# Starting the second aggregation's first gathers before the last two table tiles are stored, with a count-matrix correction on the TensorEngine

A Trainium2 kernel in raw Bass, reviewed for correctness before it was run.

## The reference

~~~python
import numpy as np
import jax
import jax.numpy as jnp
def _softmax(x, axis=-1):
    return jax.nn.softmax(x, axis=axis)
def _gelu(x):
    return jax.nn.gelu(x, approximate=True)
def _silu(x):
    return jax.nn.silu(x)
def _sigmoid(x):
    return jax.nn.sigmoid(x)
def _layernorm(x, axis=-1, eps=1e-05):
    m = jnp.mean(x, axis=axis, keepdims=True)
    v = jnp.var(x, axis=axis, keepdims=True)
    return (x - m) / jnp.sqrt(v + eps)
def _scatter_add(tgt, idx, src, axis=0):
    return tgt.at[idx].add(src)
def _segment_sum(src, seg, n):
    return jax.ops.segment_sum(src, seg, n)
kernel_name = 'mk_gnn_preln_d2_gnn_r8_c30648'
def setup_inputs(seed: int=0):
    np.random.seed(seed)
    _w = jnp.asarray
    def _rec_inputs():
        import jax
        import jax.numpy as jnp
        _gk = jax.random.key(seed)
        x = -0.0003713 + 1 * jax.random.normal(jax.random.fold_in(_gk, 1), (12500, 256), jnp.float32)
        src = jax.random.randint(jax.random.fold_in(_gk, 2), (200000,), 0, 12500, jnp.int32)
        dst = jax.random.randint(jax.random.fold_in(_gk, 3), (200000,), 0, 12500, jnp.int32)
        _o = jnp.argsort(dst, stable=True)
        src = src[_o]
        dst = dst[_o]
        return (x, src, dst)
    x, src, dst = _rec_inputs()
    def _L0_gnn_setup():
        import jax, jax.numpy as jnp
        import numpy as np
        N_NODES = 6250
        N_EDGES = 100000
        D_IN = 256
        D_H = 256
        def _gcn_conv(x, W, b, src, dst, n):
            h = x @ W
            ones = jnp.ones(src.shape[0], dtype=x.dtype)
            deg = jax.ops.segment_sum(ones, dst, num_segments=n)
            dinv = jnp.where(deg > 0, jax.lax.rsqrt(deg), 0.0)
            norm = dinv[src] * dinv[dst]
            msgs = h[src] * norm[:, None]
            out = jax.ops.segment_sum(msgs, dst, num_segments=n)
            return out + b
        key = jax.random.key(seed)
        ks = jax.random.split(key, 10)
        s = 1.0 / np.sqrt(D_H)
        x = jax.random.normal(ks[0], (N_NODES, D_IN), dtype=jnp.float32)
        edge_index = jax.random.randint(ks[1], (2, N_EDGES), 0, N_NODES, dtype=jnp.int64)
        return {'x': x, 'edge_index': edge_index, 'W_pre': jax.random.normal(ks[2], (D_IN, D_H), dtype=jnp.float32) * s, 'b_pre': jnp.zeros((D_H,), dtype=jnp.float32), 'W1': jax.random.normal(ks[3], (D_H, D_H), dtype=jnp.float32) * s, 'b1': jnp.zeros((D_H,), dtype=jnp.float32), 'W2': jax.random.normal(ks[4], (D_H, D_H), dtype=jnp.float32) * s, 'b2': jnp.zeros((D_H,), dtype=jnp.float32), 'W_post': jax.random.normal(ks[5], (D_H, D_H), dtype=jnp.float32) * s, 'b_post': jnp.zeros((D_H,), dtype=jnp.float32)}
    _L0_gnn_all = _L0_gnn_setup()
    _L0_gnn_in = {k: v for k, v in _L0_gnn_all.items() if k in ('W_pre', 'b_pre', 'W1', 'b1', 'W2', 'b2', 'W_post', 'b_post')}
    del _L0_gnn_all
    def _L1_gnn_setup():
        import jax, jax.numpy as jnp
        import numpy as np
        N, IN_CH, HEADS, OUT_CH, E = (6250, 256, 4, 64, 100000)
        key = jax.random.key(seed)
        k1, k2, k3, k4, k5 = jax.random.split(key, 5)
        x = jax.random.normal(k1, (N, IN_CH), dtype=jnp.float32)
        edge_index = jax.random.randint(k2, (2, E), 0, N, dtype=jnp.int64)
        bw = float(np.sqrt(6.0 / (IN_CH + HEADS * OUT_CH)))
        ba = float(np.sqrt(6.0 / (HEADS + OUT_CH)))
        weight = jax.random.uniform(k3, (IN_CH, HEADS * OUT_CH), jnp.float32, -bw, bw)
        attn_l = jax.random.uniform(k4, (HEADS, OUT_CH), jnp.float32, -ba, ba)
        attn_r = jax.random.uniform(k5, (HEADS, OUT_CH), jnp.float32, -ba, ba)
        return {'x': x, 'edge_index': edge_index, 'weight': weight, 'attn_l': attn_l, 'attn_r': attn_r}
    _L1_gnn_all = _L1_gnn_setup()
    _L1_gnn_in = {k: v for k, v in _L1_gnn_all.items() if k in ('weight', 'attn_l', 'attn_r')}
    del _L1_gnn_all
    return {'x': x, 'src': src, 'dst': dst, 'L0_gnn_W_pre': _L0_gnn_in['W_pre'], 'L0_gnn_b_pre': _L0_gnn_in['b_pre'], 'L0_gnn_W1': _L0_gnn_in['W1'], 'L0_gnn_b1': _L0_gnn_in['b1'], 'L0_gnn_W2': _L0_gnn_in['W2'], 'L0_gnn_b2': _L0_gnn_in['b2'], 'L0_gnn_W_post': _L0_gnn_in['W_post'], 'L0_gnn_b_post': _L0_gnn_in['b_post'], 'L1_gnn_weight': _L1_gnn_in['weight'], 'L1_gnn_attn_l': _L1_gnn_in['attn_l'], 'L1_gnn_attn_r': _L1_gnn_in['attn_r']}
def reference(x, src, dst, L0_gnn_W_pre, L0_gnn_b_pre, L0_gnn_W1, L0_gnn_b1, L0_gnn_W2, L0_gnn_b2, L0_gnn_W_post, L0_gnn_b_post, L1_gnn_weight, L1_gnn_attn_l, L1_gnn_attn_r):
    import jax
    import jax.numpy as jnp
    def _L0_gnn_ref(x, edge_index, W_pre, b_pre, W1, b1, W2, b2, W_post, b_post):
        import jax, jax.numpy as jnp
        import numpy as np
        N_NODES = 6250
        N_EDGES = 100000
        D_IN = 256
        D_H = 256
        def _gcn_conv(x, W, b, src, dst, n):
            h = x @ W
            ones = jnp.ones(src.shape[0], dtype=x.dtype)
            deg = jax.ops.segment_sum(ones, dst, num_segments=n)
            dinv = jnp.where(deg > 0, jax.lax.rsqrt(deg), 0.0)
            norm = dinv[src] * dinv[dst]
            msgs = h[src] * norm[:, None]
            out = jax.ops.segment_sum(msgs, dst, num_segments=n)
            return out + b
        n = x.shape[0]
        loops = jnp.arange(n, dtype=edge_index.dtype)
        src = jnp.concatenate([edge_index[0], loops])
        dst = jnp.concatenate([edge_index[1], loops])
        h = x @ W_pre + b_pre
        h = _gcn_conv(h, W1, b1, src, dst, n)
        h = jax.nn.relu(h)
        h = _gcn_conv(h, W2, b2, src, dst, n)
        h = jax.nn.relu(h)
        y = h @ W_post + b_post
        return y
    def _L1_gnn_ref(x, edge_index, weight, attn_l, attn_r):
        import jax, jax.numpy as jnp
        import numpy as np
        N, IN_CH, HEADS, OUT_CH, E = (6250, 256, 4, 64, 100000)
        heads, out_ch = attn_l.shape
        n = x.shape[0]
        xt = jnp.matmul(x, weight).reshape(-1, heads, out_ch)
        row, col = (edge_index[0], edge_index[1])
        alpha_l = jnp.einsum('ehd,hd->eh', xt[row], attn_l)
        alpha_r = jnp.einsum('ehd,hd->eh', xt[col], attn_r)
        alpha = jax.nn.softmax(jax.nn.leaky_relu(alpha_l + alpha_r, 0.01), axis=1)
        tmp = jnp.einsum('nh,nhd->nd', alpha[:n], xt[col[:n]])
        out = jnp.broadcast_to(tmp[:, None, :], (n, heads, out_ch))
        return out.reshape(n, heads * out_ch)
    edge_index = jnp.stack([src, dst])
    h = jnp.maximum(_layernorm(x, axis=-1), 0.0)
    x = x + _L0_gnn_ref(h, edge_index, L0_gnn_W_pre, L0_gnn_b_pre, L0_gnn_W1, L0_gnn_b1, L0_gnn_W2, L0_gnn_b2, L0_gnn_W_post, L0_gnn_b_post)
    h = jnp.maximum(_layernorm(x, axis=-1), 0.0)
    x = x + _L1_gnn_ref(h, edge_index, L1_gnn_weight, L1_gnn_attn_l, L1_gnn_attn_r)
    return x
_drawn_inputs = setup_inputs
def setup_inputs(seed=0):
    import zlib
    import numpy as np
    out = dict(_drawn_inputs(seed))
    spreads = {'L0_gnn_b_pre': (0.0, 0.1),
     'L0_gnn_b1': (0.0, 0.1),
     'L0_gnn_b2': (0.0, 0.1),
     'L0_gnn_b_post': (0.0, 0.1)}
    factors = {}
    for name, (base, spread) in spreads.items():
        noise = np.random.default_rng([zlib.crc32(name.encode()), seed]).standard_normal(out[name].shape)
        drawn = base * np.exp(spread * noise) if base else spread * noise
        out[name] = jnp.asarray(drawn.astype(out[name].dtype))
    for name, factor in factors.items():
        out[name] = (out[name] * factor).astype(out[name].dtype)
    return out
~~~

## The kernel before

This version passed the check below.

Parts that the change does not touch are left out, as marked.

~~~python
import concourse.bass as bass
from concourse import mybir
from contextlib import ExitStack
F32 = mybir.dt.float32
BF16 = mybir.dt.bfloat16
I32 = mybir.dt.int32
ALU = mybir.AluOpType
ACT = mybir.ActivationFunctionType
AX = mybir.AxisListType
P = 128
CPG = 8
WIN = 80
LOW = 32
QUART = 8
UNITS = 7
BR = 4
HALF = 1
GPI = 2 * HALF
CPH = CPG * HALF
CPI = 2 * CPH
RING = 4
PORTIONS = 6
SLOTS = PORTIONS * CPG
AR = 8
XR = 2
OB = 4
FB = 7
EPS = 1e-5
SLOPE = 0.01
def ceil(a, b):
    return -(-a // b)
def build_gnn(nc, x, src, dst, W_pre, b_pre, W1, b1, W2, b2, W_post, b_post, weight, attn_l,
              attn_r, out):
    N, D = x.shape
    E = src.shape[0]
    HEADS, DH = attn_l.shape
    KH = D // P
    TILES = ceil(N, P)
    LAST = N - (TILES - 1) * P
    NP = TILES * P
    ITERS = ceil(E, CPI * P)
    CHUNKS = ITERS * CPI
    GROUPS = ITERS * GPI
    HALVES = ITERS * 2
    FULL = E // P
    REST = E % P
    RAW = ceil(CHUNKS, P)
    XW = D + HEADS
    BATCHES = TILES // FB
    TOP = NP - WIN
    W = D + 4
    GT = 2 * FB
    NG = TILES // GT
    XB = min(7, BATCHES - 1)
    HT = TILES // 2
    SUMS = 3
    EC = TILES
    EH = ceil(EC, CPH)
    KT = min(max((EH - 1) // 2 - (EH % 2), 0), TILES - 2) + 2
    PICK = KT + 5
    PARTS = [(b * FB, FB) for b in range(BATCHES - 1)] + [(TILES - FB, 4), (TILES - 3, 3)]
    assert E >= NP and KT < PICK and PICK + EH <= TILES - 2
    assert TILES % (2 * FB) == 0 and ITERS == TILES and KH == 2 and HEADS * DH == D and CPG == CPH
    assert TILES % GT == 0 and NG >= 3 and RAW * P >= CHUNKS and GROUPS <= 512 and XR <= FB
    tab1 = nc.dram_tensor("tab1", (NP, W), F32).ap()
    tab2 = nc.dram_tensor("tab2", (NP, D), F32).ap()
    xres = nc.dram_tensor("xres", (NP, D), F32).ap()
    xtab = nc.dram_tensor("xtab", (NP, XW), F32).ap()
    ltab = nc.dram_tensor("ltab", (NP, HEADS), F32).ap()
    dscr = nc.dram_tensor("dscr", (TILES, P), F32).ap()
    dst_row = dst.rearrange("(a e) -> a e", a=1)
    with ExitStack() as ctx:
        def sb(name, shape, dt=F32):
            return ctx.enter_context(nc.sbuf_tensor(name, shape, dt))
        def sem(name):
            return ctx.enter_context(nc.semaphore(name))
        acc = sb("acc", [P, AR, W])
        idx = sb("idx", [P, CHUNKS + CPI], I32)
# ... lines 79 to 83 left out
        BIG = SLOTS * W + EC * P + P
# ... lines 85 to 94 left out
        stage = sb("stage", [P, 1], I32)
        Wc = sb("Wc", [P, KH, D])
        W2s = sb("W2s", [P, KH, D])
        Wp = sb("Wp", [P, KH, D])
        Wx = sb("Wx", [P, KH, D + 2 * HEADS])
        bc_row = sb("bc_row", [1, D])
        bp_bc = sb("bp_bc", [P, D])
        b1_c = sb("b1_c", [P, KH])
        b2_bc = sb("b2_bc", [P, D])
        xin = sb("xin", [P, 2, FB, D])
        h = sb("h", [P, D])
        hT = sb("hT", [P, KH, P])
        lcol = sb("lcol", [P, TILES, HEADS])
        lsrc = sb("lsrc", [P, EC, HEADS])
        ldst = sb("ldst", [P, EH * CPH, HEADS])
        ends = sb("ends", [P, EH, HEADS])
        tsb = sb("tsb", [P, 2, D])
        dcol_i = sb("dcol_i", [P, 1], I32)
        dcol = sb("dcol", [P, 2])
        xinF = xin[:, :, :, :].rearrange("p b t d -> p (b t d)")
        X1 = XR * D
        tmp = xinF[:, X1:X1 + 2 * W].rearrange("p (b d) -> p b d", b=2)
        X2 = X1 + 2 * W
        z = xinF[:, X2:X2 + D].rearrange("p (k n) -> p k n", k=KH)
        zc = xinF[:, X2 + D:X2 + 2 * D].rearrange("p (k n) -> p k n", k=KH)
        sd_row = xinF[0:1, X2 + 2 * D:X2 + 2 * D + P]
        X3 = X2 + 2 * D + P
        kept = xinF[:, X3:X3 + KT * XW].rearrange("p (t w) -> p t w", t=KT)
        xo = xinF[:, X3:X3 + D + 2 * HEADS]
        assert X3 + KT * XW <= 2 * FB * D and XW >= D + HEADS
        h_last = tmp[:, 0, 0:D]
        hT_last = tsb[:, :, :].rearrange("p t (k n) -> p t k n", k=KH)
        stats = sb("stats", [P, 2, 6])
        mv = sb("mv", [P, 2, 2])
        rs = sb("rs", [P, 4, 2])
        nrm = sb("nrm", [P, 2, 2])
        flag_i = sb("flag_i", [1, 1], I32)
        Gf = big[:, :]
        G = big[:, 0:SLOTS * W].rearrange("p (j d) -> p j d", d=W)
        selT = big[:, SLOTS * W:SLOTS * W + EC * P].rearrange("p (c e) -> p c e", c=EC)
        GG = big[:, 0:(HT + 1) * W].rearrange("p (j d) -> p j d", d=W)
        comb = big[:, 0:EH * D].rearrange("p (m d) -> p m d", m=EH)
        obr = big[:, EH * D:EH * D + OB * FB * D].rearrange("p (q f d) -> p q f d", q=OB, f=FB)
# ... lines 138 to 144 left out
        RW = RAW * P
        GC = CPH * (4 * FB + 1)
        def part(at, n):
            return Gf[:, at:at + n]
        xb = part(0, XB * FB * W).rearrange("p (b t w) -> p b t w", b=XB, t=FB)
# ... lines 150 to 168 left out
        BW = LOW * 5 * CPH // 2
# ... lines 170 to 172 left out
        AW = QUART * GC // 2
# ... lines 174 to 190 left out
        CW = 4 * QUART
# ... lines 192 to 210 left out
        ps = [ctx.enter_context(nc.psum_tensor(f"ps{i}", [P, 4 * 512], F32)) for i in range(2)]
# ... lines 212 to 249 left out
        s_degc = sem("s_degc")
        s_droot = sem("s_droot")
        s_dve = sem("s_dve")
        p_x = [sem(f"p_x{s}") for s in range(XB)]
        p_w = [sem(f"p_w{s}") for s in range(XB)]
        p_v = sem("p_v")
        p_sd = sem("p_sd")
        p_ln = sem("p_ln")
        p_h = sem("p_h")
        p_col = sem("p_col")
        g_in = [sem(f"g_in{s}") for s in range(PORTIONS)]
        g_sel = sem("g_sel")
        a_in = [sem(f"a_in{s}") for s in range(AR)]
        g_agg = sem("g_agg")
        g_add = sem("g_add")
        c_tmp = sem("c_tmp")
        c_T = sem("c_T")
        c_out = sem("c_out")
        c_z = sem("c_z")
        c_l = sem("c_l")
        c_m = sem("c_m")
        c_a = sem("c_a")
        c1_w = [sem("c1_w0"), sem("c1_w1")]
        c2_x = [sem(f"c2_x{s}") for s in range(XR)]
        c2_r = sem("c2_r")
# ... lines 275 to 309 left out
        f_ends = sem("f_ends")
        f_comb = sem("f_comb")
        f_rows = sem("f_rows")
        s_passed = {e: sem(f"s_passed_{e}") for e in ("pool", "dve", "pe", "sp")}
        block = ctx.enter_context(nc.Block())
        def hold(eng, name, signal, value):
            eng.wait_ge(signal, value)
            eng.sem_inc(s_passed[name], 1)
        C = FULL + (REST > 0)
        whole = FULL // P * P
        def landed(H):
            return 16 * sum(min(CPG, C - n % HALVES * CPG) for n in range(H % PORTIONS, H + 1, PORTIONS))
        def cols(t):
            return bass.ds(t * P, P)
        def row(T, n=D):
            return acc[:, T % AR if isinstance(T, int) else 0, 0:n]
        def width(c):
            return D if c else W
        def stored(s):
            return len(range(s, BATCHES, XB))
        def first_tile(n):
            return min(max(n // 2 - (n % 2 == 0), 0), TILES - 2)
        def due(t):
            return 0 <= t < TILES
        @block.sync
        def _(sp):
# ... lines 336 to 358 left out
            for o, i in ((wpre, W_pre), (w1s, W1), (W2s[:, :, :], W2), (Wp[:, :, :], W_post),
                         (Wx[:, :, 0:D], weight)):
                sp.dma_start(o, i.rearrange(kpd, p=P)).then_inc(s_wload, 16)
            sp.dma_start(bp_bc[:, :], b_post.rearrange("(a d) -> a d", a=1).to_broadcast([P, D])).then_inc(s_wload, 16)
            for a, w in enumerate((attn_r, attn_l)):
                sp.dma_start(attn[:, a, :], w.rearrange("(a h) d -> a (h d)", a=1).to_broadcast([P, D])).then_inc(s_wload, 16)
            sp.dma_start(b2_bc[:, :], b2.rearrange("(a d) -> a d", a=1).to_broadcast([P, D])).then_inc(s_bload, 16)
            with nc.allow_non_contiguous_dma(reason="bias columns of 256 values"):
                sp.dma_start(bpre_c, b_pre.rearrange("(k p) -> p k", p=P)).then_inc(s_bload, 16)
# ... lines 368 to 378 left out
            def store_tab2(t):
                sp.wait_ge(c_out, t + 2)
                sp.dma_start(tab2[cols(t), :], tsb[:, t % 2 if isinstance(t, int) else 0, :])\
                  .then_inc(c1_w[t % 2 if isinstance(t, int) else 0], 16)
            def store_l(t):
                sp.wait_ge(c2_xo, t + 1)
# ... lines 385 to 389 left out
            def store_res(t):
                sp.wait_ge(c_out, t + (TILES + 2))
                sp.dma_start(xres[cols(t), :], row(t + TILES)).then_inc(c2_r, 16)
            def load_x(t, rows):
# ... lines 394 to 407 left out
            def fast_output():
# ... lines 409 to 419 left out
                K = len(PARTS)
# ... lines 421 to 429 left out
                            sp.wait_ge(c2_r, 16 * TILES + 16)
                        sp.wait_ge(f_out[n % OB], 16 * (n // OB))
                        load_part(n)
                for q in range(OB):
                    sp.wait_ge(f_out[q], 16 * (len(range(q, K, OB)) + (q == (K - 1) % OB)))
            def load_self(c, t):
                T = t + c * TILES
                s = T % AR
                sp.dma_start(row(T, width(c)), (tab2 if c else tab1)[cols(t), :]).then_inc(a_in[s], 16)
            for s in range(XB):
                sp.wait_ge(p_w[s], 16 * stored(s))
            with sp.If(bad == 0):
                for t in range(AR):
                    load_self(0, t)
                for t in range(TILES + 2):
                    if t + AR < TILES:
                        sp.wait_ge(c_tmp, t + 1)
                        load_self(0, t + AR)
                    if t >= 2:
                        store_tab2(t - 2)
                for t in range(XR):
                    load_x(t, P)
                for t in range(AR):
                    if t == 0:
                        for s in range(2):
                            sp.wait_ge(c1_w[s], 16 * (TILES // 2 + 1))
                    sp.wait_ge(c_tmp, t + TILES - AR + 1)
                    load_self(1, t)
                for t in range(TILES + 1):
                    if t < TILES:
                        store_res(t)
                        if t + XR < TILES:
                            load_x(t + XR, LAST if t + XR == TILES - 1 else P)
                    if 1 <= t < TILES - 1:
                        store_l(t - 1)
                    if t + AR < TILES:
                        sp.wait_ge(c2_r, 16 * (t + 2))
                        sp.wait_ge(c2_h, t + 1)
# ... lines 468 to 472 left out
            with sp.Else():
                sp.wait_ge(s_deg, 1)
                sp.dma_start(dscr.rearrange("t p -> (t p)").unsqueeze(0), deg).then_inc(s_dout, 16)
                sp.wait_ge(s_dout, 16)
                sp.dma_start(degr, dscr).then_inc(s_din, 16)
# ... lines 478 to 482 left out
                sp.wait_ge(w_ts, 16 * (TILES + 1))
                def tile(c, t, last):
                    hold(sp, "sp", c_out, t + (c * TILES + 1))
                    if c:
# ... lines 487 to 494 left out
                    else:
                        hold(sp, "sp", c_out, t + 2)
                        sp.dma_start(tab2[cols(t), :], tsb[:, 0, :]).then_inc(c1_w[0], 16)
                for c in range(2):
                    for s in range(2):
# ... lines 500 to 502 left out
                        if c:
                            sp.wait_ge(c1_w[0], 16 * (TILES + 1))
                        sp.dma_start(GG[:, 1:HT + 1, 0:n],
                                     (tab2 if c else tab1)[s * HT * P:(s + 1) * HT * P, :].rearrange("(t p) d -> p t d", p=P))\
# ... lines 507 to 534 left out
        def _(pool):
# ... lines 536 to 540 left out
            pool.affine_select(out=ident[:, :], in_=ident[:, :], compare_op=ALU.not_equal, fill=1.0,
                               base=0, pattern=[[-1, P]], channel_multiplier=1).then_inc(s_const, 1)
            pool.iota(iota_high, [[1, QUART], [0, GC]], base=0, channel_multiplier=0,
                      allow_small_or_imprecise_dtypes=True).then_inc(s_iota, 1)
            pool.iota(iota_low, [[0, 5 * CPH // 4], [1, LOW], [0, 4]], base=0, channel_multiplier=0,
                      allow_small_or_imprecise_dtypes=True).then_inc(s_iota, 1)
            pool.iota(pidx_i, [[0, 1]], base=0, channel_multiplier=1).then_inc(s_iota, 1)
            pool.iota(same, [[0, QUART], [1, 4]], base=0, channel_multiplier=0,
                      allow_small_or_imprecise_dtypes=True).then_inc(s_iota, 1)
            pool.iota(place, [[-LOW, 4], [1, P]], base=0, channel_multiplier=0,
                      allow_small_or_imprecise_dtypes=True).then_inc(s_iota, 1)
            pool.memset(xb[:, :, :, D + 1:W], 0.0).then_inc(s_iota, 1)
            pool.iota(iota[:, :], [[1, P]], base=0, channel_multiplier=0,
                      allow_small_or_imprecise_dtypes=True).then_inc(s_iota, 1)
            pool.iota(pidx, [[0, 1]], base=0, channel_multiplier=1,
                      allow_small_or_imprecise_dtypes=True).then_inc(s_iota, 1)
            def gather(to, table, index):
                return pool.indirect_dma_start(out=to, out_offset=None, in_=table,
                                               in_offset=bass.IndirectOffsetOnAxis(ap=index, axis=0))
            def source_values():
                pool.wait_ge(c2_w, 16 * (TILES - 1) + 32)
                for k, (c0, n) in enumerate(PARTS):
                    for t in range(c0, c0 + n):
                        gather(lsrc[:, t, :], ltab, idx[:, t:t + 1]).then_inc(f_in[k], 16)
            def attention_rows():
                pool.wait_ge(c2_w, 32 * TILES + 32)
                with pool.Fori(0, BATCHES // 2) as j:
                    for q in range(2):
                        hold(pool, "pool", f_idx[q], j + 1)
                        for t in range(FB):
                            gather(xg[:, q, t, :], xtab, fst[:, q, 0, t:t + 1]).then_inc(f_in[q], 16)
                            gather(lg[:, q, t, :], ltab, fst[:, q, 1, t:t + 1]).then_inc(f_in[q], 16)
            pool.wait_ge(s_flag, 1)
            bad = pool.value_load(flag_i[0:1, 0:1], min_val=0, max_val=1)
            for s in range(XB):
                pool.wait_ge(p_w[s], 16 * stored(s))
            with pool.If(bad == 0):
                for c, table in enumerate((tab1, tab2)):
                    if c:
                        for s in range(2):
                            pool.wait_ge(c1_w[s], 16 * (TILES // 2 + 1))
                    for n in range(HALVES):
                        H = n + c * HALVES
                        s = H % PORTIONS
                        if H >= PORTIONS:
                            pool.wait_ge(g_agg, H - PORTIONS + 1)
                        for j in range(min(CPG, C - n * CPG)):
                            gather(G[:, s * CPG + j, 0:width(c)], table, idx[:, n * CPG + j:n * CPG + j + 1]).then_inc(g_in[s], 16)
                source_values()
            with pool.Else():
                for c, table in enumerate((tab1, tab2)):
                    pool.wait_ge(w_ts, 16 * (TILES + 1))
                    if c:
                        pool.wait_ge(c1_w[0], 16 * (TILES + 1))
                    with pool.Fori(0, 2 * C) as k:
                        hold(pool, "pool", w_idx, k + (2 * c * C + 1))
                        gather(GG[:, 0, 0:width(c)], table, stage[:, 0:1]).then_inc(w_in[c], 16)
                attention_rows()
        @block.scalar
        def _(act):
            act.wait_ge(s_esrc, 16 * (1 + (FULL % P > 0) + (REST > 0)))
            act.copy(rawf_s, raw_s).then_inc(s_raws, 1)
            n = 0
            for k in range(0, RAW, 4):
                w = min(min(4, RAW - k) * P, CHUNKS - k * P)
                act.wait_ge(s_sT, n + 1)
                act.copy(idx[:, k * P:k * P + w], pT[n % 2][:, 0:w]).then_inc(s_sTc, 1)
                n += 1
            for g in range(NG):
# ... lines 610 to 621 left out
                if g == 1:
                    act.wait_ge(s_wc, 1)
                    act.copy(Wc[:, :, :].rearrange("p k d -> p (k d)"), pD[:, 0:KH * D])
                    act.copy(bc_row[:, :], pT[0][0:1, 0:D]).then_inc(s_wcc, 1)
            for s in range(XB):
                act.wait_ge(p_w[s], 16 * stored(s))
# ... lines 628 to 634 left out
            act.wait_ge(s_flag, 1)
            def lift(t, of=pT[0]):
                act.wait_ge(c_T, t + 3)
                act.copy(zc[:, :, :].rearrange("p k n -> p (k n)"), of[:, 0:D])
                act.copy(sd_row, of[0:1, D:D + P]).then_inc(c_l, 1)
            def relu_mixed(t):
                act.wait_ge(c_m, t + 1)
# ... lines 642 to 645 left out
            def relu_rows(t):
                act.wait_ge(c_T, t + (TILES + 3))
                act.wait_ge(c_a, t + (TILES + 1))
                act.activation(z[:, :, :].rearrange("p k n -> p (k n)"), pT[0][:, 0:D], ACT.Relu).then_inc(c_z, 1)
            def table_row(t):
                if isinstance(t, int):
                    act.wait_ge(c1_w[t % 2], 16 * (t // 2 + 1))
                else:
                    act.wait_ge(c1_w[0], t * 16 + 16)
                act.wait_ge(c_a, t + 2)
                act.activation(tsb[:, t % 2 if isinstance(t, int) else 0, :], pA[0][:, 0:D], ACT.Copy, scale=dinv[:, bass.ds(t, 1)]).then_inc(c_out, 1)
            def root(t):
                act.wait_ge(c2_var, t + 1)
# ... lines 659 to 662 left out
            def normed_turned(t):
                act.wait_ge(c2_hT, t + 1)
                act.copy(hT[:, :, :].rearrange("p k n -> p (k n)"), pT[1][:, 0:D]).then_inc(c2_hTc, 1)
            def projected(t):
                act.wait_ge(c2_w, t * 32 + 32)
                act.wait_ge(c2_px, t + 1)
                act.copy(xo[:, :], pX[:, 0:D + 2 * HEADS]).then_inc(c2_xo, 1)
            def put_f(b, q):
                act.copy(fst[:, q, 0, :], fdst[:, bass.ds(b * FB, FB)])
                act.copy(fst[:, q, 1, :], idx[:, bass.ds(b * FB, FB)]).then_inc(f_idx[q], 1)
            def exps(b, n=FB):
                act.wait_ge(f_sh, b + 1)
                act.activation(sm[:, 3, 0:n, :], sm[:, 2, 0:n, :], ACT.Exp).then_inc(f_e, 1)
            def values_out(t):
                act.wait_ge(c2_px, t + 1)
                if t < KT:
                    act.copy(kept[:, t, :], pX[:, 0:XW])
                    act.copy(lcol[:, t, :], pX[:, XW:XW + HEADS]).then_inc(c2_xo, 1)
                else:
                    if PICK <= t < PICK + EH:
                        m = t - PICK
                        act.copy(ldst[:, m * CPH:(m + 1) * CPH, :].rearrange("p c h -> p (c h)"),
                                 pX[:, HEADS:HEADS + CPH * HEADS])
                    act.copy(lcol[:, t, :], pX[:, 0:HEADS]).then_inc(c2_xo, 1)
            def relu_last():
                act.wait_ge(c_T, 2 * TILES + 2)
                act.activation(zc[:, :, :].rearrange("p k n -> p (k n)"), agg[0][:, 0:D], ACT.Relu).then_inc(c_z, 1)
            def normed_last():
# ... lines 691 to 697 left out
                act.wait_ge(c2_hT, t + 1)
                act.copy(hT_last.rearrange("p t k n -> p (t k n)"), pD[:, 0:2 * D]).then_inc(c2_hTc, 1)
                act.wait_ge(c2_px, t + 1)
                act.copy(lcol[:, t:t + 2, :].rearrange("p t h -> p (t h)"), pX[:, 0:2 * HEADS]).then_inc(c2_xo, 2)
            def selT_copy(n, part):
                c0 = n * CPH + 4 * part
                w = min(4, EC - c0)
                if w > 0:
                    act.wait_ge(f_T, 2 * n + part + 1)
                    act.copy(selT[:, c0:c0 + w, :].rearrange("p c e -> p (c e)"), pT[1][:, 0:w * P]).then_inc(f_Tc, 1)
            def general_attention():
                put_f(0, 0)
                put_f(1, 1)
                with act.Fori(0, BATCHES // 2 - 1) as j:
                    for q in range(2):
                        exps(2 * j + q)
                        act.wait_ge(f_ob, 2 * j + q + 1)
                        put_f(2 * j + 2 + q, q)
                for q in range(2):
                    exps(BATCHES - 2 + q)
            bad = act.value_load(flag_i[0:1, 0:1], min_val=0, max_val=1)
            with act.If(bad == 0):
                for i in range(ITERS - 3):
                    for n in (2 * i, 2 * i + 1):
                        selT_copy(n, 0)
                        if n % 2 == 0:
                            selT_copy(n, 1)
                    if due(i - 4):
                        table_row(i - 4)
                    if due(i - 3):
                        relu_mixed(i - 3)
                    selT_copy(2 * i + 1, 1)
                    if due(i - 2):
                        lift(i - 2)
                table_row(TILES - 7)
                relu_mixed(TILES - 6)
# ... lines 734 to 788 left out
            with act.Else():
# ... lines 790 to 793 left out
                for c in range(2):
                    for s in range(2):
                        with act.Fori(0, C) as k:
                            act.wait_ge(w_done, k + ((2 * c + s) * C + 1))
                            act.copy(stage[:, 0:1], idx[:, bass.ds(k, 1)]).then_inc(w_idx, 1)
                        with act.Fori(s * HT, (s + 1) * HT) as t:
                            if c == 0:
# ... lines 801 to 811 left out
        def _(pe):
            def transposes(to, of, last):
                for k in range(KH):
                    ins = pe.transpose(to[:, k * P:(k + 1) * P], of(k), ident[:, :])
# ... lines 816 to 836 left out
            for g in range(NG):
# ... lines 838 to 864 left out
                if g == 1:
                    pe.wait_ge(s_viol, 1)
                    pe.matmul(agg[1][0:1, 0:1], fsum[:, 4:5], ones[:, 0:1], start=True, stop=True).then_inc(s_vsum, 1)
                    pe.wait_ge(s_sTc, ceil(RAW, 4))
                    pe.wait_ge(s_wload, 16 * 8)
                    for k in range(KH):
# ... lines 871 to 890 left out
            def turn(c, t, b, to=pT[0]):
                T = t + c * TILES
# ... lines 893 to 910 left out
            def project(c, t):
                T = t + c * TILES
                pe.wait_ge(c_z, T + 2)
                pe.wait_ge(c_out, T + 1)
                dense(pA[0], lambda k: z[:, k, :], (Wp if c else W2s)[:, :, :], c_a)
            def turn_normed(t):
# ... lines 917 to 921 left out
            def attention_values(t):
# ... lines 923 to 930 left out
                if 0 <= m < EH:
                    if m == 0:
                        pe.wait_ge(f_ends, EH)
                        pe.wait_ge(f_Tc, ceil(EC, 4))
                    for j in range(min(CPH, EC - m * CPH)):
                        at = HEADS * (1 + j)
# ... lines 937 to 947 left out
            def chunk(c, n, j):
                H = n + c * HALVES
                if j == 0:
                    pe.wait_ge(g_sel, H + 1)
                    pe.wait_ge(g_in[H % PORTIONS], landed(H))
                    if H >= SUMS:
                        pe.wait_ge(g_add, 2 * (H - SUMS + 1))
                if c == 0 and j % 4 == 0:
                    turn_sel(n, j // 4)
                n_c = D if c else D + 1
                last = min(CPH, C - n * CPH) - 1
                if j > last:
                    return
                ins = pe.matmul(sums[H % SUMS][:, 0:n_c], sel[:, H % RING * CPH + j, :], G[:, H % PORTIONS * CPG + j, 0:n_c],
                                start=(j == 0), stop=(j == last))
                if j == last:
                    ins.then_inc(g_agg, 1)
            def project_last():
                pe.wait_ge(c_z, 2 * TILES + 1)
                dense(agg[1], lambda k: zc[:, k, :], Wp[:, :, :], c_a)
            def attention_last():
                t = TILES - 2
                for a, x_a in enumerate((h, h_last)):
                    pe.wait_ge(c2_h, t + a + 1)
                    for k in range(KH):
                        ins = pe.transpose(pD[:, (a * KH + k) * P:(a * KH + k + 1) * P], x_a[:, k * P:(k + 1) * P], ident[:, :])
                ins.then_inc(c2_hT, 1)
                pe.wait_ge(c2_hTc, t + 1)
                for a in range(2):
                    for k in range(KH):
# ... lines 978 to 989 left out
                    ins = pe.matmul(px[k % 2][:, f, :], selT[:, c, :], comb[:, c // CPH, :], start=True, stop=True)
                ins.then_inc(f_rows, 1)
            with pe.If(bad == 0):
                for i in range(ITERS - 3):
                    for j in range(CPI):
                        if j == 10 and due(i - 4):
                            project(0, i - 4)
                        if j == 12 and due(i - 3):
                            mix(i - 3)
                        if j == 14 and due(i - 2):
                            turn(0, i - 2, i % 2)
                        chunk(0, 2 * i + j // CPH, j % CPH)
                for j in range(CPI):
                    if j == 1:
                        project(0, TILES - 7)
                    if j == 2:
                        mix(TILES - 6)
                    if j == 4:
                        turn(0, TILES - 5, (TILES - 5) % 2)
                    if j == 8:
                        project(0, TILES - 6)
                    if j == 10:
                        mix(TILES - 5)
                    if j == 15:
                        project(0, TILES - 5)
# ... lines 1015 to 1107 left out
        def _(dve):
# ... lines 1109 to 1223 left out
            for g in range(NG):
                digits(g)
                for u, hs in enumerate(units(g)):
# ... lines 1227 to 1264 left out
                    if g == 2:
                        if u == 0:
                            dve.wait_ge(s_vsum, 1)
                            dve.tensor_scalar(flag_i[0:1, 0:1], agg[1][0:1, 0:1], 0.0, None, ALU.is_gt).then_inc(s_flag, 1)
                        if u == 1:
                            dve.wait_ge(s_iota, 9)
# ... lines 1271 to 1295 left out
            tally_sum(NG - 1)
            with_loop(NG - 1)
            rooted(NG - 1)
            scales(NG - 1)
            dve.wait_ge(s_bload, 48)
            dve.wait_ge(s_flag, 1)
            bad = dve.value_load(flag_i[0:1, 0:1], min_val=0, max_val=1)
            def select(H):
                s, n = H % RING, H % HALVES
                dve.tensor_tensor(sel[:, s * CPH:(s + 1) * CPH, :],
                                  rel[:, n * CPH:(n + 1) * CPH].unsqueeze(2).to_broadcast([P, CPH, P]),
                                  iota_p.unsqueeze(1).to_broadcast([P, CPH, P]), ALU.is_equal).then_inc(g_sel, 1)
            def rows(c, t, b, before):
                T = t + c * TILES
                dve.wait_ge(c_T, T + before)
                if c:
                    dve.scalar_tensor_tensor(out=tmp[:, b, 0:D], in0=row(T), scalar=dinv[:, bass.ds(t, 1)],
                                             in1=bias_p, op0=ALU.mult, op1=ALU.add).then_inc(c_tmp, 1)
                else:
                    dve.tensor_scalar(tmp[:, b, 0:D + 1], row(T, D + 1), dinv[:, bass.ds(t, 1)], None, ALU.mult)\
                       .then_inc(c_tmp, 1)
            def residual(t):
                summed(t)
                scaled(t)
            def summed(t):
                chain = Chain(c2_dve)
                more = t * 9
                s = t % XR if isinstance(t, int) else 0
                dve.wait_ge(c2_x[s], 16 * (t // XR + 1) if isinstance(t, int) else t * 16 + 16)
                chain(dve.tensor_tensor(tsb[:, 0, :], xin[:, 0, s, :], bp_bc[:, :], ALU.add), more)
                dve.wait_ge(c_a, t + (TILES + 2))
# ... lines 1327 to 1329 left out
                chain(dve.bn_aggr(mv[:, 0, :], stats[:, 0, :]), more)
                dve.tensor_scalar(rs[:, 0, 0:1], mv[:, 0, 1:2], EPS, None, ALU.add).then_inc(c2_var, 1)
                assert chain.at == 4
            def scaled(t):
# ... lines 1334 to 1343 left out
            def residual_last():
# ... lines 1345 to 1349 left out
                for a, sum_a in enumerate((pA[0], agg[1])):
# ... lines 1351 to 1354 left out
                    link(dve.bn_aggr(mv[:, a, :], stats[:, a, :]))
                dve.tensor_scalar(rs[:, 0, :], mv[:, :, 1], EPS, None, ALU.add).then_inc(c2_var, 1)
                dve.wait_ge(c2_sd, t + 1)
                link(dve.reciprocal(rs[:, 2, :], rs[:, 1, :]))
# ... lines 1359 to 1436 left out
            with dve.If(bad == 0):
# ... lines 1438 to 1441 left out
                for c in range(2):
                    loaded, wide = 0, D if c else D + 1
                    for n in range(HALVES):
                        H = n + c * HALVES
# ... lines 1446 to 1451 left out
                        for a, mask in enumerate((here, beyond)):
                            T = at + a + c * TILES
# ... lines 1454 to 1465 left out
                        if c and n < HALVES - 2 and due(n // 2 - 3):
                            if n % 2:
                                scaled(n // 2 - 3)
                            else:
                                if n == 6:
                                    for s in range(2):
                                        dve.wait_ge(c1_w[s], 16 * (TILES // 2 + 1))
                                summed(n // 2 - 3)
                        if c and n == HALVES - 3:
                            summed(TILES - 4)
                        if c and n == HALVES - 2:
                            summed(TILES - 3)
                        if c and n == 2 * PICK + 4:
                            ends_values()
                    dve.wait_ge(g_add, 2 * (c + 1) * HALVES)
                    for t in (TILES - 2, TILES - 1):
                        rows(c, t, t % 2, 1)
                    if c:
                        residual_last()
                combine()
                for b in range(len(PARTS)):
                    attend_rows(b)
            with dve.Else():
                link.at = links
                link(dve.tensor_copy(bias_p, b2_bc[:, :]))
                for s in range(XB):
                    dve.wait_ge(p_w[s], 16 * stored(s))
                link(dve.memset(deg, 1.0))
                with dve.Fori(0, E) as e:
                    n = dve.value_load(dst_row[0:1, bass.ds(e, 1)], min_val=0, max_val=N - 1)
                    dve.tensor_scalar(deg[0:1, bass.ds(n, 1)], deg[0:1, bass.ds(n, 1)], 1.0, None, ALU.add).then_inc(w_deg, 1)
                    dve.wait_ge(w_deg, e + 1)
                dve.sem_inc(s_deg, 1)
# ... lines 1499 to 1505 left out
                with dve.Fori(0, TILES) as t:
                    dve.wait_ge(w_tl, t * 16 + 16)
                    dve.tensor_scalar(GG[:, 1, :], GG[:, 1, :], drs[:, 3, bass.ds(t, 1)], None, ALU.mult).then_inc(w_tm, 1)
                dve.memset(dcol_i[:, :], -1).then_inc(w_dstf, 1)
                for c in range(2):
                    n = width(c)
                    for s in range(2):
                        done = (2 * c + s) * C
                        hold(dve, "dve", w_self, 16 * (2 * c + s + 1))
                        with dve.Fori(0, C) as k:
                            dve.wait_ge(w_dst[c], k * 16 + 16 * (s * C + 1))
                            dve.tensor_scalar(dcol[:, 0:1], dcol_i[:, :], -float(P * HT * s), None, ALU.add).then_inc(w_col, 1)
                            hold(dve, "dve", w_col, k * (HT + 1) + (done * (HT + 1) + 1))
                            dve.memset(dcol_i[:, :], -1).then_inc(w_dstf, 1)
                            with dve.Fori(0, HT) as t:
                                dve.tensor_scalar(sel[:, 0, :], iota[:, :], dcol[:, 0:1], None, ALU.is_equal).then_inc(w_sel, 1)
                                dve.wait_ge(w_sel, k * HT + t + (done * HT + 1))
                                dve.tensor_scalar(dcol[:, 0:1], dcol[:, 0:1], -float(P), None, ALU.add).then_inc(w_col, 1)
                                hold(dve, "dve", w_col, k * (HT + 1) + t + (done * (HT + 1) + 2))
                                dve.wait_ge(w_sum, k * HT + t + (done * HT + 1))
# ... lines 1526 to 1541 left out
_INS = ["x", "src", "dst", "L0_gnn_W_pre", "L0_gnn_b_pre", "L0_gnn_W1", "L0_gnn_b1", "L0_gnn_W2",
        "L0_gnn_b2", "L0_gnn_W_post", "L0_gnn_b_post", "L1_gnn_weight", "L1_gnn_attn_l",
        "L1_gnn_attn_r"]
def kernel(**inputs):
# ... lines 1546 to 1551 left out
    for name in _INS:
        a = _np.ascontiguousarray(inputs[name])
        arrays[f"in_{name}_dram"] = a
        args.append(nc.dram_tensor(f"in_{name}_dram", a.shape, _mybir.dt.from_np(a.dtype), kind="ExternalInput").ap())
    args.append(nc.dram_tensor("out_0_dram", inputs["x"].shape, F32, kind="ExternalOutput").ap())
# ... lines 1557 to 1560 left out
~~~

## The change

The second graph layer used to wait for all of `tab2` before its first gather. This version lets the first `EARLY` = 3 groups gather once all but the last two tiles are stored, sending sources that fall in those tiles to a zero row appended at `tab2[NP]`. The missing contributions are restored by matmuls of per-group count matrices `amat` with the two last tiles, still resident in `tsb`. The count matrices are built during the first layer from one-hot bf16 matrices, in the PSUM bank `pT[1]` once the `selT` transposes have finished with it.

~~~diff
--- before.py
+++ after.py
@@ -23,8 +23,9 @@
 SLOTS = PORTIONS * CPG
 AR = 8
 XR = 2
 OB = 4
+EARLY = 3
 FB = 7
 EPS = 1e-5
 SLOPE = 0.01
 def ceil(a, b):
@@ -62,9 +63,9 @@
     assert E >= NP and KT < PICK and PICK + EH <= TILES - 2
     assert TILES % (2 * FB) == 0 and ITERS == TILES and KH == 2 and HEADS * DH == D and CPG == CPH
     assert TILES % GT == 0 and NG >= 3 and RAW * P >= CHUNKS and GROUPS <= 512 and XR <= FB
     tab1 = nc.dram_tensor("tab1", (NP, W), F32).ap()
-    tab2 = nc.dram_tensor("tab2", (NP, D), F32).ap()
+    tab2 = nc.dram_tensor("tab2", (NP + 1, D), F32).ap()
     xres = nc.dram_tensor("xres", (NP, D), F32).ap()
     xtab = nc.dram_tensor("xtab", (NP, XW), F32).ap()
     ltab = nc.dram_tensor("ltab", (NP, HEADS), F32).ap()
     dscr = nc.dram_tensor("dscr", (TILES, P), F32).ap()
@@ -103,8 +104,11 @@
         b2_bc = sb("b2_bc", [P, D])
         xin = sb("xin", [P, 2, FB, D])
         h = sb("h", [P, D])
         hT = sb("hT", [P, KH, P])
+        eidx = sb("eidx", [P, EARLY * CPG], I32)
+        esrc = sb("esrc", [P, 3, EARLY * CPG])
+        amat = sb("amat", [P, EARLY, 2 * P])
         lcol = sb("lcol", [P, TILES, HEADS])
         lsrc = sb("lsrc", [P, EC, HEADS])
         ldst = sb("ldst", [P, EH * CPH, HEADS])
         ends = sb("ends", [P, EH, HEADS])
@@ -120,9 +124,13 @@
         sd_row = xinF[0:1, X2 + 2 * D:X2 + 2 * D + P]
         X3 = X2 + 2 * D + P
         kept = xinF[:, X3:X3 + KT * XW].rearrange("p (t w) -> p t w", t=KT)
         xo = xinF[:, X3:X3 + D + 2 * HEADS]
+        kept_bf = xinF[:, X3:X3 + 3 * CPG * P // 2].bitcast(BF16)
+        assert X3 + 3 * CPG * P // 2 <= 2 * FB * D and EARLY <= PORTIONS and 2 * EARLY * CPG <= 2 * P
         assert X3 + KT * XW <= 2 * FB * D and XW >= D + HEADS
+        esel = kept_bf[:, 0:CPG * P].rearrange("p (j n) -> p j n", j=CPG)
+        eone = kept_bf[:, CPG * P:3 * CPG * P].rearrange("p (a j m) -> p a j m", a=2, j=CPG)
         h_last = tmp[:, 0, 0:D]
         hT_last = tsb[:, :, :].rearrange("p t (k n) -> p t k n", k=KH)
         stats = sb("stats", [P, 2, 6])
         mv = sb("mv", [P, 2, 2])
@@ -258,8 +266,12 @@
         p_h = sem("p_h")
         p_col = sem("p_col")
         g_in = [sem(f"g_in{s}") for s in range(PORTIONS)]
         g_sel = sem("g_sel")
+        e_zero = sem("e_zero")
+        e_sel = sem("e_sel")
+        e_cnt = sem("e_cnt")
+        e_mat = sem("e_mat")
         a_in = [sem(f"a_in{s}") for s in range(AR)]
         g_agg = sem("g_agg")
         g_add = sem("g_add")
         c_tmp = sem("c_tmp")
@@ -318,8 +330,11 @@
         C = FULL + (REST > 0)
         whole = FULL // P * P
         def landed(H):
             return 16 * sum(min(CPG, C - n % HALVES * CPG) for n in range(H % PORTIONS, H + 1, PORTIONS))
+        def early_at(n):
+            m = (n - ceil(EC, CPG) - 3) // 4
+            return m if 0 <= m < EARLY and (n - ceil(EC, CPG) - 3) % 4 == 0 else None
         def cols(t):
             return bass.ds(t * P, P)
         def row(T, n=D):
             return acc[:, T % AR if isinstance(T, int) else 0, 0:n]
@@ -438,8 +453,10 @@
                 sp.dma_start(row(T, width(c)), (tab2 if c else tab1)[cols(t), :]).then_inc(a_in[s], 16)
             for s in range(XB):
                 sp.wait_ge(p_w[s], 16 * stored(s))
             with sp.If(bad == 0):
+                sp.wait_ge(e_zero, 1)
+                sp.dma_start(tab2[NP:NP + 1, :], h[0:1, :]).then_inc(e_zero, 16)
                 for t in range(AR):
                     load_self(0, t)
                 for t in range(TILES + 2):
                     if t + AR < TILES:
@@ -449,11 +466,9 @@
                         store_tab2(t - 2)
                 for t in range(XR):
                     load_x(t, P)
                 for t in range(AR):
-                    if t == 0:
-                        for s in range(2):
-                            sp.wait_ge(c1_w[s], 16 * (TILES // 2 + 1))
+                    sp.wait_ge(c1_w[t % 2], 16 * (t // 2 + 2))
                     sp.wait_ge(c_tmp, t + TILES - AR + 1)
                     load_self(1, t)
                 for t in range(TILES + 1):
                     if t < TILES:
@@ -549,8 +564,9 @@
                       allow_small_or_imprecise_dtypes=True).then_inc(s_iota, 1)
             pool.iota(place, [[-LOW, 4], [1, P]], base=0, channel_multiplier=0,
                       allow_small_or_imprecise_dtypes=True).then_inc(s_iota, 1)
             pool.memset(xb[:, :, :, D + 1:W], 0.0).then_inc(s_iota, 1)
+            pool.memset(h[0:1, :], 0.0).then_inc(e_zero, 1)
             pool.iota(iota[:, :], [[1, P]], base=0, channel_multiplier=0,
                       allow_small_or_imprecise_dtypes=True).then_inc(s_iota, 1)
             pool.iota(pidx, [[0, 1]], base=0, channel_multiplier=1,
                       allow_small_or_imprecise_dtypes=True).then_inc(s_iota, 1)
@@ -576,17 +592,23 @@
                 pool.wait_ge(p_w[s], 16 * stored(s))
             with pool.If(bad == 0):
                 for c, table in enumerate((tab1, tab2)):
                     if c:
+                        pool.wait_ge(e_zero, 17)
+                        pool.wait_ge(e_sel, EARLY)
                         for s in range(2):
-                            pool.wait_ge(c1_w[s], 16 * (TILES // 2 + 1))
+                            pool.wait_ge(c1_w[s], 16 * (TILES // 2))
                     for n in range(HALVES):
+                        if c and n == EARLY:
+                            for s in range(2):
+                                pool.wait_ge(c1_w[s], 16 * (TILES // 2 + 1))
                         H = n + c * HALVES
                         s = H % PORTIONS
                         if H >= PORTIONS:
                             pool.wait_ge(g_agg, H - PORTIONS + 1)
                         for j in range(min(CPG, C - n * CPG)):
-                            gather(G[:, s * CPG + j, 0:width(c)], table, idx[:, n * CPG + j:n * CPG + j + 1]).then_inc(g_in[s], 16)
+                            rows_of = eidx if c and n < EARLY else idx
+                            gather(G[:, s * CPG + j, 0:width(c)], table, rows_of[:, n * CPG + j:n * CPG + j + 1]).then_inc(g_in[s], 16)
                 source_values()
             with pool.Else():
                 for c, table in enumerate((tab1, tab2)):
                     pool.wait_ge(w_ts, 16 * (TILES + 1))
@@ -714,11 +736,16 @@
                         act.wait_ge(f_ob, 2 * j + q + 1)
                         put_f(2 * j + 2 + q, q)
                 for q in range(2):
                     exps(BATCHES - 2 + q)
+            def early_counts(m):
+                act.wait_ge(e_cnt, m + 1)
+                act.copy(amat[:, m, :], pT[1][:, 0:2 * P]).then_inc(e_mat, 1)
             bad = act.value_load(flag_i[0:1, 0:1], min_val=0, max_val=1)
             with act.If(bad == 0):
                 for i in range(ITERS - 3):
+                    if early_at(2 * i - 1) is not None:
+                        early_counts(early_at(2 * i - 1))
                     for n in (2 * i, 2 * i + 1):
                         selT_copy(n, 0)
                         if n % 2 == 0:
                             selT_copy(n, 1)
@@ -957,12 +984,28 @@
                 n_c = D if c else D + 1
                 last = min(CPH, C - n * CPH) - 1
                 if j > last:
                     return
+                early = c == 1 and n < EARLY
                 ins = pe.matmul(sums[H % SUMS][:, 0:n_c], sel[:, H % RING * CPH + j, :], G[:, H % PORTIONS * CPG + j, 0:n_c],
-                                start=(j == 0), stop=(j == last))
+                                start=(j == 0), stop=(j == last and not early))
+                if early and j == last:
+                    pe.wait_ge(e_mat, EARLY)
+                    pe.wait_ge(c_out, TILES + 1)
+                    for a in range(2):
+                        ins = pe.matmul(sums[H % SUMS][:, 0:n_c], amat[:, n, a * P:(a + 1) * P], tsb[:, (TILES - 2 + a) % 2, :],
+                                        start=False, stop=(a == 1))
                 if j == last:
                     ins.then_inc(g_agg, 1)
+            def early_counts(m):
+                pe.wait_ge(e_sel, m + 1)
+                if m:
+                    pe.wait_ge(e_mat, m)
+                for a in range(2):
+                    for j in range(CPG):
+                        ins = pe.matmul(pT[1][:, a * P:(a + 1) * P], eone[:, a, j, :], esel[:, j, :],
+                                        start=(j == 0), stop=(j == CPG - 1))
+                ins.then_inc(e_cnt, 1)
             def project_last():
                 pe.wait_ge(c_z, 2 * TILES + 1)
                 dense(agg[1], lambda k: zc[:, k, :], Wp[:, :, :], c_a)
             def attention_last():
@@ -998,8 +1041,10 @@
                             mix(i - 3)
                         if j == 14 and due(i - 2):
                             turn(0, i - 2, i % 2)
                         chunk(0, 2 * i + j // CPH, j % CPH)
+                    if early_at(2 * i + 1) is not None:
+                        early_counts(early_at(2 * i + 1))
                 for j in range(CPI):
                     if j == 1:
                         project(0, TILES - 7)
                     if j == 2:
@@ -1304,8 +1349,25 @@
                 s, n = H % RING, H % HALVES
                 dve.tensor_tensor(sel[:, s * CPH:(s + 1) * CPH, :],
                                   rel[:, n * CPH:(n + 1) * CPH].unsqueeze(2).to_broadcast([P, CPH, P]),
                                   iota_p.unsqueeze(1).to_broadcast([P, CPH, P]), ALU.is_equal).then_inc(g_sel, 1)
+            def early_indices():
+                n = EARLY * CPG
+                link(dve.tensor_copy(esrc[:, 0, :], idx[:, 0:n]))
+                dve.tensor_scalar(esrc[:, 1, :], esrc[:, 0, :], float((TILES - 2) * P), float(2 * NP), ALU.is_ge, ALU.mult)
+                link(dve.tensor_scalar(esrc[:, 2, :], esrc[:, 0, :], float((TILES - 2) * P), None, ALU.subtract))
+                link(dve.tensor_tensor(esrc[:, 1, :], esrc[:, 1, :], esrc[:, 0, :], ALU.add))
+                dve.tensor_scalar(eidx[:, :], esrc[:, 1, :], float(NP), None, ALU.min)
+                link(dve.tensor_scalar(esrc[:, 0, :], esrc[:, 2, :], float(P), None, ALU.subtract))
+            def early_ones(m):
+                def against(at):
+                    return at[:, m * CPG:(m + 1) * CPG].unsqueeze(2).to_broadcast([P, CPG, P])
+                nodes = iota_p.unsqueeze(1).to_broadcast([P, CPG, P])
+                if m:
+                    dve.wait_ge(e_cnt, m)
+                dve.tensor_tensor(esel, against(rel), nodes, ALU.is_equal)
+                dve.tensor_tensor(eone[:, 0, :, :], against(esrc[:, 2, :]), nodes, ALU.is_equal)
+                dve.tensor_tensor(eone[:, 1, :, :], against(esrc[:, 0, :]), nodes, ALU.is_equal).then_inc(e_sel, 1)
             def rows(c, t, b, before):
                 T = t + c * TILES
                 dve.wait_ge(c_T, T + before)
                 if c:
@@ -1476,8 +1538,12 @@
                         if c and n == HALVES - 2:
                             summed(TILES - 3)
                         if c and n == 2 * PICK + 4:
                             ends_values()
+                        if c == 0 and early_at(n + 2) == 0:
+                            early_indices()
+                        if c == 0 and early_at(n + 1) is not None:
+                            early_ones(early_at(n + 1))
                     dve.wait_ge(g_add, 2 * (c + 1) * HALVES)
                     for t in (TILES - 2, TILES - 1):
                         rows(c, t, t % 2, 1)
                     if c:
~~~

## The check

The check is the build for the chip, then a run in the instruction-level simulator with its race detector on. The run must end, and the outputs must be finite and agree with the reference within bounds. The ways it can end:

A. it passes
B. a data race: two accesses to the same memory (SBUF, PSUM or DRAM) that nothing orders, a PSUM bank conflict among them
C. a semaphore race: a wait that different increments can meet, or an increment or clear that is not ordered with a wait and can change what the wait sees
D. deadlock or hang: instructions wait on each other for ever, whether the build finds the cycle, the simulator stops, or the run times out
E. NaN or inf turns up in an output or on the way
F. wrong values: finite, but they differ from the reference by more than the check allows
G. a read of memory that was never written or still holds another tile's data, or an access out of bounds
H. the build refuses the kernel: no space, an operand or instruction that the hardware rules do not allow, or a check of the builder such as low-precision accumulation
I. the chip stops the program with an error

## The review, before the run

Constants: TILES = ITERS = 98, HALVES = 196, CPG = CPH = 8, EC = 98, `ceil(EC, CPG)` = 13, EARLY = 3, C = 1563, NP = 12544.

**Schedule of the new steps (least trust).** Three engines place their part through `early_at(n)`. It returns m only if `(n - ceil(EC, CPG) - 3) % 4 == 0`, that is n - 16 divisible by 4. Only n = 16, 20 and 24 give an m, and all three are even.
- DVE asks `early_at(n + 2) == 0` and `early_at(n + 1)` with n running over every half. `early_indices` is emitted at n = 14, and `early_ones` at n = 15, 19 and 23.
- PE asks `early_at(2 * i + 1)`. The difference is 2i - 15, always odd, so the result is None for every i. i = 8 gives 17 - 16 = 1, i = 9 gives 3, i = 12 gives 9. PE's `early_counts` is never emitted.
- ACT asks `early_at(2 * i - 1)`. The difference is 2i - 17, also always odd. ACT's `early_counts` is never emitted.

**Counts that follow.**
- `e_cnt` is incremented only in PE's `early_counts`, so it stays 0. At n = 19 of the first layer `early_ones(1)` reaches `dve.wait_ge(e_cnt, m)` with m = 1, and DVE stops there.
- `e_sel` has then reached 1, from m = 0. Pool's `pool.wait_ge(e_sel, EARLY)` needs 3.
- `e_mat` is incremented only in ACT's `early_counts`, so it stays 0. PE's `pe.wait_ge(e_mat, EARLY)` would block in the second layer as well.
- With DVE stopped, `g_sel`, `g_add` and `c_tmp` stop advancing. PE then blocks on `g_sel` or `g_add`, Pool on `g_agg`, and ACT and SP behind them. No other engine can release DVE. This lies on the `bad == 0` path, which ordinary inputs take.

An odd base, such as 15 or 17, would match the PE and ACT calls. DVE would build the one-hots one half earlier, PE would count after the odd half, and ACT would copy in the next iteration.

**Checked and found consistent, as far as the listing shows.**
- `pT[1]`: the `selT` turns use halves 0 to 12, and the new work starts after them, so the intended reuse has room.
- `c1_w`: two parities, one initial increment of 16 each. `16 * (TILES // 2)` = 16·49 means tiles 0 to 95 are stored. SP's `16 * (t // 2 + 2)` covers tile t.
- `e_zero`: Pool adds 1, SP waits for 1, and its DMA adds 16. Pool's wait for 17 is met only by both. Mixing a compute and a DMA increment on one semaphore is unusual, but the two are ordered.
- `esel` and `eone` lie in `xinF` from X3 = 1672 and take 1536 words, ending at 3208 ≤ 3584. `tmp`, `z`, `zc` and `sd_row` end at X3. `kept` and `xo` appear to be second-layer uses.
- Index arithmetic: sources at or above 96·128 get 2·NP added and are clipped to NP, the zero row. All values are exact in fp32. `tab2` has NP + 1 rows, so index NP is in bounds.
- `esrc`: each dependent step follows a `link`, and `e_sel` would order `eidx` for Pool.
- Correction: count[s, d] as stationary operand against `tsb[(TILES - 2 + a) % 2]` gives the missing rows. `c_out` ≥ TILES + 1 covers the last tile if the counter starts at 1, as the existing waits suggest. Counts are exact in bf16 inputs with fp32 PSUM.
- Added SBUF is about 3.4 KiB per partition. The visible tensors leave room for it.

**Remaining doubts.** Early gathers name all of `tab2` while its last two tiles are being stored, which a conservative race detector could object to. `h[0:1, :]` is cleared by Pool at the start, and any preamble use of `h` is not shown. The early gathers lie behind the `e_sel` wait, which is never met, so the first doubt cannot surface before the stop.

Chances: A 2%, B 2%, C 1%, D 91%, E 0.5%, F 0.5%, G 1%, H 2%, I 0%.

Forecast: D

## The result

The version deadlocked.

~~~text
DeadlockException: Deadlock detected!
simulate(): machine quiescent with 17 timeline(s) still parked — deadlock:
  core 0 I-12234: parked on SemWait { wait: SyncWait { sync_type: semaphore, id: 180, ant_name: Some("c_a"), wait_mode: sem_ge_imm, wait_value: Some(9), wait_reg: None }, receive_overhead_ns: 8 }
  core 0 I-12236: parked on DeviceAcquire { device: Engine { engine: Activation, component: WAIT_STAGE }, role: OTHER, parts: DeviceParts { mask: 65535, mode: 0 } }
  core 0 I-15575: parked on DeviceAcquire { device: Engine { engine: PE, component: WAIT_STAGE }, role: OTHER, parts: DeviceParts { mask: 65535, mode: 0 } }
  core 0 I-15575: parked on SemWait { wait: SyncWait { sync_type: semaphore, id: 173, ant_name: Some("g_add"), wait_mode: sem_ge_imm, wait_value: Some(42), wait_reg: None }, receive_overhead_ns: 29 }
  core 0 I-15576: parked on DeviceAcquire { device: Engine { engine: PE, component: WAIT_STAGE }, role: OTHER, parts: DeviceParts { mask: 65535, mode: 0 } }
  core 0 I-15578: parked on DeviceAcquire { device: Engine { engine: PE, component: WAIT_STAGE }, role: OTHER, parts: DeviceParts { mask: 65535, mode: 0 } }
  core 0 I-197: parked on SemWait { wait: SyncWait { sync_type: semaphore, id: 174, ant_name: Some("c_tmp"), wait_mode: sem_ge_imm, wait_value: Some(10), wait_reg: None }, receive_overhead_ns: 0 }
  core 0 I-23735: parked on SemWait { wait: SyncWait { sync_type: semaphore, id: 162, ant_name: Some("e_cnt"), wait_mode: sem_ge_imm, wait_value: Some(1), wait_reg: None }, receive_overhead_ns: 7 }
  core 0 I-23736: parked on DeviceAcquire { device: Engine { engine: DVE, component: WAIT_STAGE }, role: OTHER, parts: DeviceParts { mask: 65535, mode: 0 } }
  core 0 I-23737: parked on DeviceAcquire { device: Engine { engine: DVE, component: WAIT_STAGE }, role: OTHER, parts: DeviceParts { mask: 65535, mode: 0 } }
  core 0 I-23739: parked on DeviceAcquire { device: Engine { engine: DVE, component: WAIT_STAGE }, role: OTHER, parts: DeviceParts { mask: 65535, mode: 0 } }
  core 0 I-2464: parked on SemWait { wait: SyncWait { sync_type: semaphore, id: 172, ant_name: Some("g_agg"), wait_mode: sem_ge_imm, wait_value: Some(24), wait_reg: None }, receive_overhead_ns: 8 }
  The program has branches, so an instruction said to be still to come may never run.
  Core 0: DVE is stuck at I-23735 (TensorTensor, kernel.py:1367): e_cnt (Sem162) is 0 and must be >= 1. Nothing found on this core adds to it.
[cut]
~~~

## The repair

A later version passed the same check. Against the failing version:

~~~diff
--- before.py
+++ after.py
@@ -326,20 +326,20 @@
         block = ctx.enter_context(nc.Block())
         def hold(eng, name, signal, value):
             eng.wait_ge(signal, value)
             eng.sem_inc(s_passed[name], 1)
         C = FULL + (REST > 0)
         whole = FULL // P * P
         def landed(H):
             return 16 * sum(min(CPG, C - n % HALVES * CPG) for n in range(H % PORTIONS, H + 1, PORTIONS))
         def early_at(n):
-            m = (n - ceil(EC, CPG) - 3) // 4
-            return m if 0 <= m < EARLY and (n - ceil(EC, CPG) - 3) % 4 == 0 else None
+            m, apart = divmod(n - 2 * ceil(EC, 2 * CPG) - 3, 4)
+            return m if 0 <= m < EARLY and apart == 0 else None
         def cols(t):
             return bass.ds(t * P, P)
         def row(T, n=D):
             return acc[:, T % AR if isinstance(T, int) else 0, 0:n]
         def width(c):
             return D if c else W
         def stored(s):
             return len(range(s, BATCHES, XB))
         def first_tile(n):
~~~

## Why

**The fault.** The new step is placed by one helper, asked in three engine streams:

- `m = (n - ceil(EC, CPG) - 3) // 4` with `(n - ceil(EC, CPG) - 3) % 4 == 0`. `EC` is 98 and `CPG` is 8, so `ceil(EC, CPG)` is 13. The helper answers only at n = 16, 20 and 24.
- DVE asks `early_at(n + 1)` for every half, so `early_ones` is emitted in halves 15, 19 and 23.
- PE asks `early_at(2 * i + 1)` and ACT asks `early_at(2 * i - 1)`. Both arguments are always odd, so both answers are always `None`.

PE's `early_counts` is the only code that adds to `e_cnt`, and ACT's is the only code that adds to `e_mat`. Neither is ever emitted.

**The order of events.** In half 15 DVE runs `early_ones(0)`, which waits for nothing. In half 19 it reaches `early_ones(1)`, where `dve.wait_ge(e_cnt, m)` asks for 1. In code order the increment should stand on PE before this point, after an earlier half. No such instruction exists, so DVE waits for no holder at all. The tool says so: "e_cnt (Sem162) is 0 and must be >= 1. Nothing found on this core adds to it."

The other printed waits follow from that stop:

- PE waits for `g_add` 42. From `2 * (H - SUMS + 1)` this is H = 23, which needs the adds of half 20. DVE stopped in half 19, before them.
- Pool waits for `g_agg` 24. From `H - PORTIONS + 1` this is H = 29, which needs half 23, where PE stands.
- ACT waits for `c_a` 9. From `t + 2` this is `table_row(7)`, in trip i = 11. PE issues `project(0, 7)` at j = 10 of that trip. PE stands at j = 8, the first chunk of half 23, so the projection comes later in PE's order.
- The `c_tmp` 10 wait fits `sp.wait_ge(c_tmp, t + 1)` at t = 9. DVE's `rows` feeds that semaphore.

These engines wait on DVE directly or through each other. The root is a missing producer, not a cycle.

**The repair.** The base becomes `2 * ceil(EC, 2 * CPG) + 3` = 2·7 + 3 = 17. Doubling makes the first term even, so the sum is always odd. The helper now answers at 17, 21 and 25:

- DVE emits `early_indices` in half 15 and `early_ones` in halves 16, 20 and 24.
- PE emits `early_counts` after trips i = 8, 10 and 12.
- ACT emits its copies at the start of trips i = 9, 11 and 13.

Each producer now precedes its waiter. `early_ones(1)` in half 20 waits for PE's count after half 17. PE's second count, after half 21, waits for `e_sel` 2 from half 20 and `e_mat` 1 from ACT's trip 9. All three semaphores reach `EARLY`.

This cures the fault, because the missing instructions now exist. The change to `divmod` is only a rewriting of the same quotient and remainder; the base alone matters. No other line differs in the repair shown.

**Not settled.** The failing run stopped in the first layer, so it says nothing about the second. With `e_sel` at 1 and `e_mat` at 0, `pool.wait_ge(e_sel, EARLY)` and `pe.wait_ge(e_mat, EARLY)` would also have blocked there; not run. The tool's list as printed has 12 lines for 17 parked timelines, and the output after it is cut, so not all of them are seen.

## On a chip

It would hang on a chip too whenever the `bad == 0` path is taken: DVE waits for `e_cnt` to reach 1 and no emitted instruction increments it. This rests on the code and the tool message. The Trainium skill's "Debugging Trainium Hangs" lists an unsatisfiable semaphore wait as a cause of hangs; no chip run is shown.

## The review in hindsight

The review was right, in cause and in letter. The deciding step was evaluating the shared helper at the arguments each engine really passes: "The difference is 2i - 15, always odd, so the result is None for every i." It did the same for ACT with 2i - 17, then counted `e_cnt` as 0 against a wait for 1 in half 19. The tool printed the same value and the same wait; the half follows from the code.

It also foresaw PE stopping on `g_sel` or `g_add` and Pool on `g_agg`; the run shows `g_add` and `g_agg`. Its remark that an odd base "such as 15 or 17" would match the calls names the repair's value; 15 was not run. Its remaining doubts, the early gathers beside the last stores and the cleared row of `h`, did not fail the check once the base was corrected.

## What to carry to other kernels

When one helper decides in several engine streams whether a step is emitted, evaluate it with the arguments each stream passes. A stream that asks once per pair at a fixed offset asks only odd or only even values. Where the helper's answers lie an even distance apart, a base of the other parity drops that stream's step, here with no complaint before the run. After adding a semaphore, count the increments that are really emitted, not the `then_inc` calls in a function body that may never be called. A schedule point derived from a rounded-up quotient can change parity with the size, so check that it falls on a value each caller asks; the repair rounds to the callers' stride of two and then adds an odd 3, because they ask odd values.
